# A change to a kernel

A Trainium2 kernel in raw Bass. Each change is traced through the code before it is run; then its result is given, and at the end why.

## The inputs

From the reference program:

~~~python
kernel_name = 'mk_flamingo_gated_d2_seqx_r4_1937d4'
~~~

The reference program's inputs, by name, type and shape:

~~~text
x: float32 [16, 256, 256]
ctx_1024: float32 [16, 77, 256]
mask_1x1xSxS2_fk0: float32 [1, 1, 256, 77]
mask_BxS2_bf0: bool [16, 77]
g_xattn: float32 [2]
g_ffn: float32 [2]
L0_xattn_Wq: float32 [256, 256]
L0_xattn_bq: float32 [256]
L0_xattn_Wk: float32 [256, 256]
L0_xattn_bk: float32 [256]
L0_xattn_Wv: float32 [256, 256]
L0_xattn_bv: float32 [256]
L0_xattn_Wp: float32 [256, 256]
L0_xattn_bp: float32 [256]
L0_ffn_gate_w: float32 [8, 256]
L0_ffn_w1: float32 [8, 256, 256]
L0_ffn_b1: float32 [8, 256]
L0_ffn_w2: float32 [8, 256, 256]
L0_ffn_b2: float32 [8, 256]
L0_ffn_w3: float32 [8, 256, 256]
L0_ffn_b3: float32 [8, 256]
L0_ffn_sw1: float32 [256, 256]
L0_ffn_sb1: float32 [256]
L0_ffn_sw2: float32 [256, 256]
L0_ffn_sb2: float32 [256]
L0_ffn_sw3: float32 [256, 256]
L0_ffn_sb3: float32 [256]
L1_xattn_Wq: float32 [256, 256]
L1_xattn_bq: float32 [256]
L1_xattn_Wk: float32 [256, 256]
L1_xattn_bk: float32 [256]
L1_xattn_Wv: float32 [256, 256]
L1_xattn_bv: float32 [256]
L1_xattn_Wo: float32 [256, 256]
L1_xattn_bo: float32 [256]
L1_xattn_ln1_g: float32 [256]
L1_xattn_ln1_b: float32 [256]
L1_xattn_W1: float32 [256, 1024]
L1_xattn_b1: float32 [1024]
L1_xattn_W2: float32 [1024, 256]
L1_xattn_b2: float32 [256]
L1_xattn_ln2_g: float32 [256]
L1_xattn_ln2_b: float32 [256]
L1_ffn_ln1_g: float32 [256]
L1_ffn_ln1_b: float32 [256]
L1_ffn_w1: float32 [1024, 256]
L1_ffn_b1: float32 [1024]
L1_ffn_ln2_g: float32 [1024]
L1_ffn_ln2_b: float32 [1024]
L1_ffn_w2: float32 [256, 1024]
L1_ffn_b2: float32 [256]
~~~

## The kernel

This version passes the check below. Parts that the changes do not touch are left out, as marked.

~~~python
import numpy as np
from contextlib import ExitStack
import concourse.bass as bass
from concourse import mybir
from concourse.alu_op_type import AluOpType as ALU
F32 = mybir.dt.float32
F32R = mybir.dt.float32r
U8 = mybir.dt.uint8
U32 = mybir.dt.uint32
I32 = mybir.dt.int32
ACT = mybir.ActivationFunctionType
AX = mybir.AxisListType
P = 128
BATCH, SEQ, DIM = 16, 256, 256
# ... lines 15 to 17 left out
HEADS, HD = 16, 16
EXPERTS = 8
KC = DIM // P
TILES = BATCH * SEQ // P
# ... lines 22 to 27 left out
MT = 4
MB = TILES // MT
MN = MT * P
HID = 1024
HC = HID // P
# ... lines 33 to 40 left out
ROUTED = TILES + EXPERTS - 1
SORTED = BT * ROUTED
# ... lines 43 to 53 left out
SHARED = BATCH - LATE
ALL = ROUTED + LATE
HALF = TILES // 2
RINGS = 4
# ... lines 58 to 74 left out
def after(engine, semaphore, value):
    if not (isinstance(value, int) and value <= 0):
        engine.wait_ge(semaphore, value)
class Block:
    def __init__(self, n, parity, half, base=0):
        self.n, self.z, self.half, self.base = n, parity, half, base
        self.count = n + base
    def next(self):
        return Block(self.n + 1, 1 - self.z, self.half + self.z, self.base)
    def last(self):
        return Block(self.n - 1, 1 - self.z, self.half - (1 - self.z), self.base)
def paired_blocks(engine, count, body, base=0, reach=1):
    body(Block(0, 0, 0, base), False, reach)
    with engine.Fori(0, (count - 1 - reach) // 2) as i:
        body(Block(2 * i + 1, 1, i, base), True, reach)
        body(Block(2 * i + 2, 0, i + 1, base), True, reach)
    for n in range(count - reach, count):
        body(Block(n, n % 2, n // 2, base), True, count - 1 - n)
# ... lines 93 to 103 left out
    for w1, w3, w2 in [[i[f"L0_ffn_sw{n}"] for n in (1, 3, 2)]] + [[i[f"L0_ffn_w{n}"][e] for n in (1, 3, 2)] for e in range(EXPERTS)]:
# ... lines 105 to 137 left out
def flamingo_kernel(nc, d, out):
# ... lines 139 to 144 left out
    with root:
        def sb(scope, name, shape, dt=F32):
            return scope.enter_context(nc.sbuf_tensor("s_" + name, shape, dt))
        def sem(name):
            return root.enter_context(nc.semaphore(name))
        x = sb(root, "x", [P, TILES, DIM])
        ident = sb(root, "ident", [P, P])
# ... lines 152 to 158 left out
        gates = sb(root, "gates", [P, 4])
        slots = sb(root, "slots", [P, TILES, 2], U32)
        tokens = sb(root, "tokens", [P, SORTED], U32)
# ... lines 162 to 167 stand in the diff
            ap = ones[:, 0:1]
            for _ in shape[2:]:
                ap = ap.unsqueeze(1)
            return ap.broadcast_to(shape)
        class AttentionSignals:
# ... lines 173 to 217 left out
            y_ps = sem("a_y_ps")
# ... lines 219 to 292 left out
        def split_bias(dve, bias, parts, split, count):
            dve.tensor_tensor(bias[:], bias[:], parts[:].bitcast(F32), ALU.subtract).then_inc(split, 1)
            dve.wait_ge(split, count + 1)
            dve.tensor_scalar(bias[:], bias[:], ident[:, 1:2], None, ALU.mult).then_inc(split, 1)
            dve.wait_ge(split, count + 2)
            dve.scalar_tensor_tensor(parts[:], parts[:].bitcast(F32), ident[:, 0:1], bias[:], ALU.mult, ALU.add).then_inc(split, 1)
        def attention_on_vector(dve, a, z_kept, additive_mask, tail=None, late=None):
            def weight_residue(n):
                part, i = WA_SPLIT[n]
                dve.wait_ge(a.w_round, 3 * a.stage + n + 1)
                dve.tensor_tensor(a.w_lo[:, part].rearrange("p k n -> p (k n)"), a.w_raw[:, i],
                                  a.w_hi[:, part].bitcast(F32).rearrange("p k n -> p (k n)"),
                                  ALU.subtract).then_inc(a.w_split, 1)
# ... lines 306 to 328 left out
            def x_residue(b):
                dve.wait_ge(a.x_round, b.count + 1)
                dve.tensor_tensor(a.x_lo[:].rearrange("p k n -> p (k n)"), a.misc,
                                  a.x_hi[:].bitcast(F32).rearrange("p k n -> p (k n)"),
                                  ALU.subtract).then_inc(a.x_split, 1)
# ... lines 334 to 385 left out
            def residual(b):
                dve.wait_ge(a.y_ps, b.count + 1)
                y = a.misc.rearrange("p (t c) -> p t c", t=BT)
                if a.stage == 0:
                    dve.wait_ge(a.ln_kept, b.count + 1)
                    dve.scalar_tensor_tensor(tiles(b), y, gates[:, 0:1], tiles(b), ALU.mult,
                                             ALU.add).then_inc(a.y_done, 1)
                else:
                    kept = z_kept[:, bass.ds(BT * b.n, BT), :]
                    dve.wait_ge(a.ln_kept, b.count + 1)
                    dve.tensor_tensor(kept, y, kept, ALU.add).then_inc(a.y_done, 1)
# ... lines 397 to 471 left out
            def body(b, behind, ahead):
# ... lines 473 to 521 left out
            final = Block(BATCH - 1, 1, (BATCH - 2) // 2, a.base)
# ... lines 523 to 532 left out
        def attention_on_scalar(act, a, z_kept, ffn_tokens=None, ffn_bias=None, ffn_gelu=None, ffn_rounded=None):
# ... lines 534 to 559 left out
            def exponential(b, j):
# ... lines 561 to 564 left out
                act.activation(tail.rearrange("p (h n) -> p h n", n=TAIL), a.prob[j % 2][:, :, MAIN:], ACT.Exp,
                               scale=HD ** -0.5).then_inc(a.exp_done, 1)
# ... lines 567 to 590 left out
            def body(b, behind, ahead):
# ... lines 592 to 618 left out
            final = Block(BATCH - 1, 1, (BATCH - 2) // 2, a.base)
# ... lines 620 to 636 left out
        def attention_on_tensor(pe, a, last_of_mixture=None, ffn_transpose=None, ffn_up=None):
# ... lines 638 to 665 left out
            def score(b, j):
# ... lines 667 to 673 left out
                for i in range(3):
                    for c in range(2):
                        rows = slice(c * P // 2, (c + 1) * P // 2)
# ... lines 677 to 753 left out
            def body(b, behind, ahead):
# ... lines 755 to 787 left out
            final = Block(BATCH - 1, 1, (BATCH - 2) // 2, a.base)
# ... lines 789 to 801 left out
        def attention_on_gpsimd(pool, a, z_kept, side_job):
# ... lines 803 to 881 left out
            def body(b, behind, ahead):
# ... lines 883 to 1129 left out
        def mixture_on_scalar(act, m, next_loads, next_weights):
            def normed(b):
                act.wait_ge(m.ln_rstd, b.n + 1)
                for t in range(BT):
                    tile = BT * b.n + t
                    last = act.activation(m.xn[:, tile, :], x[:, tile, :], ACT.Identity, bias=m.shift[b.z][:, t:t + 1],
                                          scale=m.rstd[b.z][:, t:t + 1])
# ... lines 1137 to 1167 left out
            def tile_values(g):
                act.wait_ge(m.rows_built, g + 1)
                after(act, m.placed_ps, 2 * (g - RINGS + 1) if g >= RINGS else 0)
                for pair in range(4):
                    for v in range(2):
                        last = act.activation(m.tile_values[g % RINGS][:, pair, v, :], m.tile_hot[g % RINGS][:, pair, :], ACT.Copy,
                                              scale=m.values[:, 2 * g + pair // 2, pair % 2, v:v + 1])
# ... lines 1175 to 1221 left out
            def output(n):
                act.wait_ge(m.y_ps, SHARED + n + 1)
                after(act, m.tile_out[n % 2], 16 * (n // 2))
                for t in range(BT):
                    last = act.activation(m.tile_y[n % 2][:, t, :], m.routed_y_bank[n % 2][:, t], ACT.Copy,
                                          scale=m.tile_weight[:, BT * n + t:BT * n + t + 1])
# ... lines 1228 to 1258 left out
        def mixture_on_vector(dve, m, mask_of_next):
# ... lines 1260 to 1338 left out
            def hot(g):
# ... lines 1340 to 1348 left out
                rows = dve.tensor_tensor(m.row_hot[g % RINGS], m.numbers[:, 0:P].unsqueeze(1).broadcast_to([P, 4, P]),
                                         row.unsqueeze(2).broadcast_to([P, 4, P]), ALU.is_equal)
                if scaled:
                    dve.wait_ge(m.route, count[0])
                    values = m.values[:, 2 * g:2 * (g + 1)].rearrange("p t s v -> p (t s) v")
                    rows = dve.tensor_tensor(m.tile_values[g % RINGS], m.tile_hot[g % RINGS].unsqueeze(2).broadcast_to([P, 4, 2, SORTED]),
# ... lines 1355 to 1379 left out
            def add(b):
                dve.wait_ge(m.y_ps, b.n + 1)
                xb = tiles(b)
# ... lines 1383 to 1491 left out
            def late_add(n):
                dve.wait_ge(m.y_ps, SHARED + n + 1)
                dve.wait_ge(m.y_done, SHARED + n)
                xb = tiles(nth(SHARED + n - ROUTED))
# ... lines 1496 to 1508 left out
        def mixture_on_tensor(pe, m):
# ... lines 1510 to 1624 left out
            def up(g, j):
                z = (g.z + j) % 2
                n = GROUP * g.n + j
                pe.wait_ge(m.up_copied, n + 1)
                pe.wait_ge(m.t_split, n + 1)
                after(pe, m.gated, SHARED + n - 1)
                hi, lo = ([m.up_w[z][:, (2 * k + lower) * MOE_CHUNK:(2 * k + lower + 1) * MOE_CHUNK] for k in range(KC)] for lower in range(2))
                for gate in range(2):
                    for o in range(KC):
                        cut = slice(gate * DIM + o * P, gate * DIM + (o + 1) * P)
                        last = product(pe, m.routed_up_ps[z][:, gate, o], [(hi[k][:, cut], lo[k][:, cut], m.x_hi[z][:, k], m.x_lo[z][:, k])
                                                                          for k in range(KC)])
                last.then_inc(m.up_done, 1)
            def down(g, j):
                z = (g.z + j) % 2
                n = GROUP * g.n + j
                w = weights(g, j)
                hi, lo = (part(w, 2 * KC + lower).rearrange("p (k c) -> p k c", k=KC) for lower in range(2))
                pe.wait_ge(m.chosen_done, n + 1)
                pe.wait_ge(m.h_split, SHARED + n + 1)
                pe.wait_ge(m.y_done, SHARED + n - 1)
                for t in range(BT):
                    tile = slice(t * P, (t + 1) * P)
                    product(pe, m.routed_y_bank[z][:, t], [(m.h_hi[z][:, k, tile], m.h_lo[z][:, k, tile], hi[:, k], lo[:, k])
                                                           for k in range(KC)], stop=False)
                    last = pe.matmul(m.routed_y_bank[z][:, t], m.choice[j][:], m.bias_parts[:, 2 * DIM:], start=False, stop=True)
                last.then_inc(m.y_ps, 1)
# ... lines 1652 to 1657 left out
            def late_up(n):
# ... lines 1659 to 1666 left out
                last.then_inc(m.up_done, 1)
            def late_down(n):
                z = n % 2
                pe.wait_ge(m.h_split, SHARED + n + 1)
# ... lines 1671 to 1676 left out
                last.then_inc(m.y_ps, 1)
# ... lines 1678 to 1707 left out
        class FeedForward(ParameterSignals):
            def __init__(self, scope, w_raw):
# ... lines 1710 to 1720 left out
                self.const_done = sem("f_const_done")
                self.y_sum = sem("f_y_sum")
                self.bn2_done = sem("f_bn2_done")
# ... lines 1724 to 1726 left out
                self.ln2_rstd = sem("f_ln2_rstd")
                self.out_scaled = sem("f_out_scaled")
                self.out_ready = sem("f_out_ready")
                self.x_done = sem("f_x_done")
                self.x1_scaled = sem("f_x1_scaled")
                self.up_done = sem("f_up_done")
                self.gelu_done = sem("f_gelu_done")
                self.h_round = sem("f_h_round")
                self.h_split = sem("f_h_split")
                self.y_ps = sem("f_y_ps")
# ... lines 1737 to 1753 left out
        def ffn_on_scalar(act, f, tail_of_attention):
            ternary_first = Block(0, 0, 0, w.base)
            first = Block(0, 0, 0, f.base)
            def tokens_rounded(b):
                act.wait_ge(f.xt_ps, b.count + 1)
                bank = f.first_xt_bank if isinstance(b.n, int) and b.n == 0 else f.xt_bank
                act.activation(f.x_hi[b.z][:], bank, ACT.Copy).then_inc(f.x_round, 1)
# ... lines 1761 to 1763 left out
            def bias_rounded():
                act.wait_ge(f.small_in, 48)
                act.activation(f.bias_parts[:], f.bias[:], ACT.Copy).then_inc(f.bias_round, 1)
            def gelu(b, m):
                at = HC * b.n + m
                act.wait_ge(f.up_done, at + 1)
                after(act, f.h_split, at - 3)
                act.activation(f.h[m % 4][:], f.up_ps[m % 4], ACT.Gelu,
                               bias=cols[:, COL_FB1 + m:COL_FB1 + m + 1]).then_inc(f.gelu_done, 1)
            def rounded(b, m):
                at = HC * b.n + m
                act.wait_ge(f.gelu_done, at + 1)
                act.activation(f.h_hi[m % 4][:], f.h[m % 4][:], ACT.Copy).then_inc(f.h_round, 1)
            tail_of_attention(first_tokens, bias_rounded, lambda m: gelu(first, m), lambda m: rounded(first, m))
            def body(b, behind, ahead):
                for m in range(HC):
# ... lines 1780 to 1782 left out
                    if m == 3 and not behind:
                        act.activation(f.out_g[:], f.norm2[:, 0], ACT.Copy, scale=gates[:, 1:2])
                        act.activation(f.out_b[:], f.norm2[:, 1], ACT.Copy, scale=gates[:, 1:2]).then_inc(f.const_done, 1)
# ... lines 1786 to 1793 left out
            paired_blocks(act, MB, body, f.base)
        def ffn_on_gpsimd(pool, f):
# ... lines 1796 to 1798 left out
            def norm_2(b):
                pool.wait_ge(f.ln2_stats, b.n + 1)
                pool.tensor_tensor(f.rstd2[:], f.var2[:], neghalf[:, 0:MT], ALU.pow).then_inc(f.ln2_rstd, 1)
            norm_1(Block(0, 0, 0, f.base))
# ... lines 1803 to 1813 stand in the diff
                        pool.wait_ge(a1.pv_ps, UNITS * 2 * BATCH)
                    if m == 1 and not behind:
                        pool.wait_ge(a1.ot_ps, 2 * BATCH)
                    if m == 2 and not behind:
                        pool.wait_ge(a1.y_ps, 2 * BATCH)
                    pool.tensor_tensor(f.h_lo[m % 4][:], f.h[m % 4][:], f.h_hi[m % 4][:].bitcast(F32),
                                       ALU.subtract).then_inc(f.h_split, 1)
            paired_blocks(pool, MB, body, f.base)
            return lambda: norm_2(Block(MB - 1, 1, (MB - 2) // 2, f.base))
# ... lines 1823 to 1850 left out
        def ffn_on_vector(dve, f, tail_of_attention):
            def x_residue(b):
                dve.wait_ge(f.x_round, b.count + 1)
                bank = f.first_xt_bank if isinstance(b.n, int) and b.n == 0 else f.xt_bank
                dve.tensor_tensor(f.x_lo[b.z][:], bank, f.x_hi[b.z][:].bitcast(F32),
                                  ALU.subtract).then_inc(f.x_split, 1)
            def sums(b):
                dve.wait_ge(f.y_ps, b.n + 1)
# ... lines 1859 to 1864 left out
            def stats_2(b):
                dve.wait_ge(f.y_sum, b.n + 1)
                for t in range(MT):
                    last = dve.bn_stats(f.stats2[:, t, :], f.y[:, t])
                last.then_inc(f.bn2_done, 1)
            def aggregate_2(b, covered):
                if not covered:
                    dve.wait_ge(f.bn2_done, b.n + 1)
                for t in range(MT):
                    last = dve.bn_aggr(f.mv2[:, t, :], f.stats2[:, t, :])
                last.then_inc(f.agg2_done, 1)
                dve.wait_ge(f.agg2_done, b.n + 1)
                dve.tensor_scalar(f.var2[:], f.mv2[:, :, 1], EPS, None, ALU.add).then_inc(f.ln2_stats, 1)
            def scale_2(b):
                for t in range(MT):
                    last = dve.scalar_tensor_tensor(f.y[:, t], f.y[:, t], f.mv2[:, t, 0:1], f.out_g[:], ALU.subtract, ALU.mult)
                last.then_inc(f.out_scaled, 1)
            def shift_2(b):
                dve.wait_ge(f.out_scaled, b.n + 1)
                dve.wait_ge(f.ln2_rstd, b.n + 1)
                for t in range(MT):
                    last = dve.scalar_tensor_tensor(f.y[:, t], f.y[:, t], f.rstd2[:, t:t + 1], f.out_b[:], ALU.mult, ALU.add)
                last.then_inc(f.out_ready, 1)
            def residual(b):
                dve.wait_ge(f.out_ready, b.n + 1)
                xb = x[:, bass.ds(MT * b.n, MT), :]
                dve.tensor_tensor(xb, xb, f.y[:], ALU.add).then_inc(f.x_done, 1)
# ... lines 1892 to 1903 left out
            def body(b, behind, ahead):
                if behind:
                    sums(b.last())
# ... lines 1907 to 1914 stand in the diff
                    stats_1(dve, f, b.next())
                if behind:
                    aggregate_2(b.last(), ahead)
                if not ahead:
                    ternary_aggregate(dve, w, ternary_first)
# ... lines 1920 to 1925 stand in the diff
                if not ahead:
                    ternary_norm(dve, w, ternary_first)
                if behind:
                    residual(b.last())
                if not behind:
                    ternary_codes_on_vector(dve, w, lambda: x_residue(b.next()))
                    dve.wait_ge(f.const_done, 1)
                elif ahead:
                    x_residue(b.next())
                if not ahead:
                    ternary_rows_on_vector(dve, w)
                    dve.wait_ge(w.ln_done, ternary_first.count + 1)
                    ternary_stats(dve, w, ternary_first.next())
                    ternary_aggregate(dve, w, ternary_first.next())
                    ternary_residue(dve, w, ternary_first)
            ternary_first = Block(0, 0, 0, w.base)
            paired_blocks(dve, MB, body, f.base)
            final = Block(MB - 1, 1, (MB - 2) // 2, f.base)
            sums(final)
            ternary_norm(dve, w, ternary_first.next())
# ... lines 1946 to 1955 stand in the diff
            def transpose_x(b):
                pe.wait_ge(f.ln_done, b.count + 1)
                after(pe, f.x_split, b.count)
                bank = f.first_xt_bank if isinstance(b.n, int) and b.n == 0 else f.xt_bank
                for k in range(KC):
                    for t in range(MT):
                        last = pe.transpose(bank[:, k, t * P:(t + 1) * P], f.x1[b.z][:, t, k * P:(k + 1) * P], ident[:])
                last.then_inc(f.xt_ps, 1)
            def up(b, m):
                part = slice(m * P, (m + 1) * P)
                pe.wait_ge(f.x_split, b.count + 1)
                after(pe, f.gelu_done, HC * b.n + m - 3)
                product(pe, f.up_ps[m % 4], [(w1[0][:, k, part], w1[1][:, k, part], f.x_hi[b.z][:, k], f.x_lo[b.z][:, k])
                                                for k in range(KC)]).then_inc(f.up_done, 1)
            def down(b, m):
                if m == 0:
                    after(pe, f.y_sum, b.n)
                    for half in range(2):
                        pe.matmul(f.y_ps_bank[:, half].rearrange("p (t c) -> p t c", c=DIM), ones_r[:],
                                  f.bias_parts[:].unsqueeze(1).broadcast_to([P, 2, DIM]), start=True, stop=False,
                                  skip_group_check=True)
                pe.wait_ge(f.h_split, HC * b.n + m + 1)
                for t in range(MT):
                    part = slice(t * P, (t + 1) * P)
                    last = product(pe, f.y_ps_bank[:, t // 2, t % 2 * DIM:(t % 2 + 1) * DIM],
                                   [(f.h_hi[m % 4][:, part], f.h_lo[m % 4][:, part], w2[0][:, m], w2[1][:, m])],
                                   start=False, stop=m == HC - 1)
                if m == HC - 1:
                    last.then_inc(f.y_ps, 1)
            first = Block(0, 0, 0, f.base)
            tail_of_attention(lambda: transpose_x(first), lambda m: up(first, m))
            def body(b, behind, ahead):
                if behind:
                    up(b, 0)
                    up(b, 1)
                for m in range(2, HC):
                    if behind or m > 3:
                        up(b, m)
                    if m == 2 and not behind:
# ... lines 1995 to 2001 stand in the diff
                if not behind:
                    pe.wait_ge(w.size_done, 1)
                    pe.wait_ge(a1.y_done, 2 * BATCH + 1)
                if ahead:
                    transpose_x(b.next())
                down(b, HC - 2)
                down(b, HC - 1)
            paired_blocks(pe, MB, body, f.base)
        class Ternary(ParameterSignals):
            def __init__(self, scope):
# ... lines 2012 to 2042 left out
                self.up_done = sem("r_up_done")
                self.gelu_done = sem("r_gelu_done")
                self.gh_done = sem("r_gh_done")
                self.bn2_done = sem("r_bn2_done")
                self.agg2_done = sem("r_agg2_done")
                self.norm_step = sem("r_norm_step")
                self.rg_done = sem("r_rg_done")
                self.ht_ps = sem("r_ht_ps")
                self.h_round = sem("r_h_round")
                self.h_split = sem("r_h_split")
                self.y_ps = sem("r_y_ps")
                self.centred = sem("r_centred")
                self.x_shift = sem("r_x_shift")
                self.x_done = sem("r_x_done")
            def work_buffers(self, work):
# ... lines 2058 to 2071 left out
                self.stats2 = [sb(work, f"t_stats2{z}", [P, 2, 6]) for z in four]
                self.mv2 = [sb(work, f"t_mv2{z}", [P, 2]) for z in four]
                self.var2 = [sb(work, f"t_var2{z}", [P, 1]) for z in four]
                self.rstd2 = [sb(work, f"t_rstd2{z}", [P, 1]) for z in four]
                self.rg = [sb(work, f"t_rg{z}", [P, 1]) for z in four]
                self.h_hi = [sb(work, f"t_h_hi{z}", [P, HC, P], F32R) for z in two]
# ... lines 2078 to 2084 stand in the diff
        def ternary_weights_on_tensor(pe, w):
            pe.wait_ge(w.sums_done, 1)
            pe.matmul(w.total, ones[:], w.sums[:], start=True, stop=True).then_inc(w.total_ps, 1)
        def ternary_sums_on_vector(dve, w):
            dve.wait_ge(w.raw_in, 32)
            for n in range(2):
                last = dve.tensor_reduce(w.sums[:, n:n + 1], w.raw[:, n], AX.X, ALU.add, apply_absolute_value=True)
            last.then_inc(w.sums_done, 1)
        def ternary_codes_on_vector(dve, w, residue_of_second):
# ... lines 2094 to 2099 left out
            dve.tensor_scalar(w.size[:], w.total, 1.0 / (HID * DIM), 1e-5, ALU.mult, ALU.max).then_inc(w.size_done, 1)
# ... lines 2101 to 2112 left out
            dve.tensor_scalar(w.b1[:], w.b1[:], w.scale[:, 0:1], None, ALU.mult).then_inc(w.scale_done, 1)
# ... lines 2114 to 2129 left out
        def x_rounded(act, w, b):
            act.wait_ge(w.x_affine, KC * (b.n + 1))
            act.activation(w.x_hi[b.z][:], w.xa[:], ACT.Copy).then_inc(w.x_round, 1)
        def ternary_on_scalar(act, w):
            def bias_laid(t):
                act.activation(w.up_ps[:, t % 2].rearrange("p b n -> p (b n)"), w.b1[:], ACT.Copy).then_inc(w.biased, 1)
# ... lines 2136 to 2138 left out
            act.wait_ge(f.y_ps, MB)
            def gelu(b, t):
                at = MT * b.n + t
                act.wait_ge(w.up_done, at + 1)
                after(act, w.gh_done, at - 1)
# ... lines 2144 to 2149 stand in the diff
                after(act, w.y_ps, at - 1)
                act.activation(w.h_hi[t % 2][:], w.ht_bank.rearrange("p b (k n) -> p (b k) n", n=P),
                               ACT.Copy).then_inc(w.h_round, 1)
            def body(b, behind, ahead):
                for t in range(MT):
# ... lines 2155 to 2161 stand in the diff
                    if t >= 1:
                        rounded(b, t - 1)
                    elif behind:
                        rounded(b.last(), MT - 1)
# ... lines 2166 to 2172 stand in the diff
        def ternary_on_gpsimd(pool, w, last_norm_of_ffn):
            def scale_h(b, t):
                at = MT * b.n + t
                pool.wait_ge(w.gelu_done, at + 1)
                after(pool, w.ht_ps, at - 1)
                pool.tensor_tensor(w.gh[t % 2][:], w.h[t % 2][:], w.g2[:], ALU.mult).then_inc(w.gh_done, 1)
            def norm_2(b, t):
                at = MT * b.n + t
                pool.wait_ge(w.agg2_done, at + 1)
                pool.tensor_tensor(w.var2[t][:], w.mv2[t][:, 1:2], eps_tile[:, 0:1], ALU.add).then_inc(w.norm_step, 1)
                pool.wait_ge(w.norm_step, 2 * at + 1)
                pool.tensor_tensor(w.rstd2[t][:], w.var2[t][:], neghalf[:, 0:1], ALU.pow).then_inc(w.norm_step, 1)
                pool.wait_ge(w.norm_step, 2 * at + 2)
                pool.tensor_tensor(w.rg[t][:], w.rstd2[t][:], w.neg_gate[:], ALU.mult).then_inc(w.rg_done, 1)
            def shift(b, half):
                pool.wait_ge(w.ln_done, b.count + 1)
                xb = x[:, bass.ds(MT * b.n + half * MT // 2, MT // 2), :]
                pool.tensor_tensor(xb, xb, w.shift_row[:].unsqueeze(1).broadcast_to([P, MT // 2, DIM]),
                                   ALU.add).then_inc(w.x_shift, 1)
            pool.wait_ge(w.ter_in, 48)
            ternary_inverse_std(pool, w, Block(1, 1, 0, w.base))
# ... lines 2194 to 2200 stand in the diff
                        norm_2(b, t - 1)
                    elif behind:
                        norm_2(b.last(), MT - 1)
                    if t == 0 and ahead and behind:
                        ternary_inverse_std(pool, w, b.next())
                    if t == 1 and not behind:
                        pool.wait_ge(w.rows_done, 2)
                    if t in (1, 2):
                        shift(b, t - 1)
            paired_blocks(pool, MB, body, w.base)
            norm_2(Block(MB - 1, 1, (MB - 2) // 2, w.base), MT - 1)
        def ternary_stats(dve, w, b):
            for t in range(MT):
                last = dve.bn_stats(w.stats1[:, t, :], x[:, bass.ds(MT * b.n + t, 1), :])
            last.then_inc(w.bn_done, 1)
        def ternary_aggregate(dve, w, b):
            if isinstance(b.n, int):
                dve.wait_ge(w.bn_done, b.count + 1)
            for t in range(MT):
                last = dve.bn_aggr(w.mv1[:, t, :], w.stats1[:, t, :])
            last.then_inc(w.agg1_done, 1)
            dve.wait_ge(w.agg1_done, b.n + 1)
            dve.tensor_scalar(w.var1[:], w.mv1[:, :, 1], 1.0 + EPS, EPS * EPS, ALU.mult, ALU.add).then_inc(w.ln_stats, 1)
        def ternary_norm(dve, w, b):
            dve.wait_ge(w.ln_rstd, b.count + 1)
            after(dve, w.xk_ps, KC * b.n)
            for t in range(MT):
                last = dve.tensor_scalar(w.xn[:, t, :], x[:, bass.ds(MT * b.n + t, 1), :].rearrange("p o c -> p (o c)"),
                                         w.mv1[:, t, 0:1], w.rstd1[:, t:t + 1], ALU.subtract, ALU.mult)
            last.then_inc(w.ln_done, 1)
        def ternary_residue(dve, w, b):
# ... lines 2232 to 2244 stand in the diff
                dve.bn_aggr(w.mv2[t][:], w.stats2[t][:].rearrange("p c s -> p (c s)")).then_inc(w.agg2_done, 1)
            def residue(b, t):
                dve.wait_ge(w.h_round, MT * b.n + t + 1)
                dve.tensor_tensor(w.h_lo[t % 2][:], w.ht_bank.rearrange("p b (k n) -> p (b k) n", n=P),
                                  w.h_hi[t % 2][:].bitcast(F32), ALU.subtract).then_inc(w.h_split, 1)
            def residual(b, t):
                at = MT * b.n + t
# ... lines 2252 to 2258 stand in the diff
                    dve.wait_ge(w.x_shift, 2 * b.n + t // 2 + 1)
                xt = x[:, bass.ds(at, 1), :].rearrange("p o c -> p (o c)")
                dve.scalar_tensor_tensor(xt, w.y[:], w.rg[t][:], xt, ALU.mult, ALU.add).then_inc(w.x_done, 1)
            def rows():
                dve.wait_ge(w.rows_ps, 1)
                dve.tensor_copy(w.mean_row[:], w.rows_ps_bank[:, 0])
                dve.tensor_scalar(w.shift_row[:], w.b2[:], gates[:, 3:4], None, ALU.mult).then_inc(w.rows_done, 1)
                dve.wait_ge(w.rows_done, 1)
                dve.scalar_tensor_tensor(w.shift_row[:], w.rows_ps_bank[:, 1], w.gate[:], w.shift_row[:], ALU.mult,
                                         ALU.add).then_inc(w.rows_done, 1)
            def body(b, behind, ahead):
# ... lines 2270 to 2304 stand in the diff
            if k == 0:
                pe.wait_ge(w.ln_done, b.count + 1)
            after(pe, w.x_affine, KC * b.n + k)
            for t in range(MT):
                last = pe.transpose(w.xt_bank[:, t * P:(t + 1) * P], w.xn[:, t, k * P:(k + 1) * P], ident[:])
            last.then_inc(w.xk_ps, 1)
# ... lines 2311 to 2317 stand in the diff
                for c in range(2):
                    n = slice(c * 512, (c + 1) * 512)
                    ps = w.up_ps[:, t % 2, c]
                    for k in range(KC):
# ... lines 2322 to 2328 stand in the diff
                if isinstance(b.n, int) and at == 0:
                    pe.wait_ge(f.y_sum, MB)
                after(pe, w.h_split, at)
# ... lines 2332 to 2344 stand in the diff
                pe.wait_ge(w.x_affine, KC)
                for n in range(2):
                    for k in range(HC):
                        pe.matmul(w.rows_ps_bank[:, n], w.rows_hi[:, n, k], w2[:, k], start=k == 0, stop=False)
                        last = pe.matmul(w.rows_ps_bank[:, n], w.rows_lo[:, n, k], w2[:, k], start=False, stop=k == HC - 1)
                last.then_inc(w.rows_ps, 1)
            pe.wait_ge(w.scale_done, 1)
            def body(b, behind, ahead):
# ... lines 2353 to 2359 stand in the diff
                        transpose_h(b, t - 1)
                    elif behind:
                        transpose_h(b.last(), MT - 1)
# ... lines 2363 to 2366 left out
                    if t >= 2:
                        down(b, t - 2)
                    elif behind:
# ... lines 2370 to 2378 stand in the diff
        normed_scope = root.enter_context(ExitStack())
        sb(normed_scope, "moe_last_place", [P, (EXPERTS + 1) * EXPERT_COLS - 2 * MOE_CHUNK], F32R)
        normed_t = [sb(normed_scope, f"normed_t{z}", [P, MOE_CHUNK]) for z in range(2)]
# ... lines 2382 to 2413 left out
        def _(sp):
# ... lines 2415 to 2422 left out
            def spread(a, b):
                sp.wait_ge(a.k_split, b.count + 1)
                for h in range(HPC):
                    rows = slice(h * HD, (h + 1) * HD)
                    sp.dma_start(a.kd[b.z][rows, :, :, h % (HPC // 2), :].bitcast(F32), a.k_parts[b.z][rows].bitcast(F32)).then_inc(a.kd_in[b.z], 16)
# ... lines 2428 to 2436 left out
            def body(b, behind, ahead):
# ... lines 2438 to 2451 left out
            def body(b, behind, ahead):
# ... lines 2453 to 2470 left out
            for b in range(BATCH):
                sp.wait_ge(w.x_done, BT * (b + 1))
# ... lines 2473 to 2475 left out
        def _(pool):
            pool.memset(ident[:], 0.0).then_inc(pool_const, 1)
# ... lines 2478 to 2491 left out
            def split_moe(b):
# ... lines 2493 to 2496 left out
                pool.tensor_tensor(lo, moe_raw[b.z][:], hi.bitcast(F32), ALU.subtract).then_inc(side_split, 1)
            attention_on_gpsimd(pool, a0, None, split_moe)
            mixture_on_gpsimd(pool, mix)
            def split_ffn(b):
# ... lines 2501 to 2504 left out
                pool.tensor_tensor(ffn_lo[:, part], ffn_raw[b.z][:], ffn_hi[:, part].bitcast(F32),
                                   ALU.subtract).then_inc(side_split, 1)
# ... lines 2507 to 2510 left out
        def _(act):
# ... lines 2512 to 2520 left out
            act.activation(ones_r[:], ones[:], ACT.Copy).then_inc(consts_done, 1)
# ... lines 2522 to 2526 left out
            for n, (part, i) in enumerate(WA_SPLIT):
                act.wait_ge(a0.w_in[i], 16)
                act.activation(a0.w_hi[:, part].rearrange("p k n -> p (k n)"), a0.w_raw[:, i], ACT.Copy).then_inc(a0.w_round, 1)
# ... lines 2530 to 2539 left out
            def second_weights(n):
                part, i = WA_SPLIT[n]
                act.wait_ge(a1.w_in[i], 32)
                act.activation(a1.w_hi[:, part].rearrange("p k n -> p (k n)"), a1.w_raw[:, i], ACT.Copy).then_inc(a1.w_round, 1)
# ... lines 2544 to 2549 left out
        def _(dve):
# ... lines 2551 to 2564 left out
            end_of_ffn = ffn_on_vector(dve, f, lambda tail: attention_on_vector(dve, a1, z_sum, None, tail, late))
# ... lines 2566 to 2583 left out
~~~

## The check

Each version is built for the chip and then run in the instruction-level simulator with its race detector on. The run must end, and the outputs must be finite and agree with the reference within bounds. A version can fail by a data race, a semaphore race, a deadlock, NaN or inf, wrong values, a read of memory that it has not written, or a refusal by the build. The simulator fills memory that was never written with NaN and refuses most reads of bytes that still belong to an earlier tile.

## Change 1, to the kernel above

~~~diff
--- before.py
+++ after.py
@@ -162,6 +162,7 @@
         PSUM = root.enter_context(nc.psum_tensor("PSUM", [P, 8, 512], F32))
         consts_in = sem("consts_in")
         consts_done = sem("consts_done")
+        f_x_biased = sem("f_x_biased")
         pool_const = sem("pool_const")
         gates_done = sem("gates_done")
         def one(shape):
@@ -1803,11 +1804,15 @@
             def body(b, behind, ahead):
                 for m in range(HC):
                     at = HC * b.n + m
-                    if m == 1 and behind:
+                    if m == 2 and behind:
                         norm_2(b.last())
                     if m == 2 and not ahead:
                         ternary_inverse_std(pool, w, Block(0, 0, 0, w.base))
-                    if m == 1 and ahead:
+                    if m == HC - 2 and not ahead:
+                        pool.wait_ge(f.const_done, 1)
+                        xb = x[:, MT * b.n:MT * (b.n + 1), :]
+                        pool.tensor_tensor(xb, xb, f.out_b[:].unsqueeze(1).broadcast_to([P, MT, DIM]), ALU.add).then_inc(f_x_biased, 1)
+                    if m == 2 and ahead:
                         norm_1(b.next())
                     pool.wait_ge(f.h_round, at + 1)
                     if m == 0 and not behind:
@@ -1907,8 +1912,6 @@
                     stats_2(b.last())
                 if not ahead:
                     ternary_stats(dve, w, ternary_first)
-                if not behind:
-                    ternary_sums_on_vector(dve, w)
                 if ahead:
                     if behind:
                         dve.wait_ge(f.bn2_done, b.n)
@@ -1920,6 +1923,8 @@
                 if ahead:
                     aggregate_1(dve, f, b.next())
                     apply_1(dve, f, b.next())
+                if not behind:
+                    ternary_sums_on_vector(dve, w)
                 if behind:
                     scale_2(b.last())
                     shift_2(b.last())
@@ -1946,10 +1951,16 @@
             def last_stats():
                 stats_2(final)
                 aggregate_2(final, False)
-            def last_residual():
-                residual(final)
+            def last_sum():
+                dve.wait_ge(f.out_scaled, MB)
+                dve.wait_ge(f.ln2_rstd, MB)
+                dve.wait_ge(f_x_biased, 1)
+                for t in range(MT):
+                    xt = x[:, MT * final.n + t, :]
+                    last = dve.scalar_tensor_tensor(xt, f.y[:, t], f.rstd2[:, t:t + 1], xt, ALU.mult, ALU.add)
+                last.then_inc(f.x_done, 1)
                 dve.wait_ge(f.x_done, MB)
-            return last_stats, lambda: scale_2(final), lambda: shift_2(final), last_residual
+            return last_stats, lambda: scale_2(final), last_sum
         def ffn_on_tensor(pe, f, tail_of_attention):
             w1 = [both[:, 0:KC * HID].rearrange("p (k n) -> p k n", k=KC) for both in (ffn_hi, ffn_lo)]
             w2 = [both[:, KC * HID:].rearrange("p (k n) -> p k n", k=HC) for both in (ffn_hi, ffn_lo)]
@@ -1995,7 +2006,7 @@
                         up(b, 3)
                         pe.wait_ge(f.bias_split, 3)
                     down(b, m - 2)
-                    if m == HC - 3 and not behind:
+                    if m == HC - 2 and not behind:
                         ternary_weights_on_tensor(pe, w)
                     if m >= HC - KC and not ahead:
                         ternary_transpose(pe, w, Block(0, 0, 0, w.base), m - (HC - KC))
@@ -2078,7 +2089,7 @@
                 self.h_lo = [sb(work, f"t_h_lo{z}", [P, HC, P], F32R) for z in two]
                 self.up_ps = PSUM[:, 0:4, :].rearrange("p (z b) n -> p z b n", z=2)
                 self.ht_bank = PSUM[:, 4:6, :]
-                self.y_bank = PSUM[:, 6, 0:DIM]
+                self.y_bank = [PSUM[:, 6, z * DIM:(z + 1) * DIM] for z in two]
                 self.xt_bank = PSUM[:, 7, :]
                 self.rows_ps_bank = PSUM[:, 6:8, 0:DIM]
                 self.total = PSUM[:, 7, 0:2]
@@ -2144,6 +2155,19 @@
                 after(act, w.bn2_done, at - 1)
                 act.activation(w.h[t % 2][:], w.up_ps[:, t % 2].rearrange("p b n -> p (b n)"), ACT.Gelu,
                                scale=w.size[:, 0:1]).then_inc(w.gelu_done, 1)
+            def last_gelu():
+                act.wait_ge(w.gh_done, MT * MB - 2)
+                act.wait_ge(w.bn2_done, MT * MB - 2)
+                for c in range(2):
+                    act.wait_ge(w.up_done, MT * MB + c)
+                    act.activation(w.h[1][:, c * 512:(c + 1) * 512], w.up_ps[:, 1, c], ACT.Gelu,
+                                   scale=w.size[:, 0:1]).then_inc(w.gelu_done, 1)
+            def last_rounded():
+                act.wait_ge(w.y_ps, MT * MB - 2)
+                for c in range(2):
+                    act.wait_ge(w.ht_ps, MT * MB + c)
+                    act.activation(w.h_hi[1][:, c * HC // 2:(c + 1) * HC // 2], w.up_ps[:, 0, c].rearrange("p (k n) -> p k n", n=P),
+                                   ACT.Copy).then_inc(w.h_round, 1)
             def rounded(b, t):
                 at = MT * b.n + t
                 act.wait_ge(w.ht_ps, at + 1)
@@ -2155,7 +2179,10 @@
                     if t == 3 and ahead:
                         x_affine(act, w, b.next(), 1)
                         x_rounded(act, w, b.next())
-                    gelu(b, t)
+                    if t == MT - 1 and not ahead:
+                        last_gelu()
+                    else:
+                        gelu(b, t)
                     if ahead or t < 2:
                         act.wait_ge(w.gelu_done, MT * b.n + t + 1)
                         bias_laid(t)
@@ -2166,7 +2193,7 @@
                     if t == 2 and ahead:
                         x_affine(act, w, b.next(), 0)
             paired_blocks(act, MB, body, w.base)
-            rounded(Block(MB - 1, 1, (MB - 2) // 2, w.base), MT - 1)
+            last_rounded()
         def ternary_inverse_std(pool, w, b):
             pool.wait_ge(w.ln_stats, b.count + 1)
             pool.tensor_tensor(w.rstd1[:], w.var1[:], neghalf[:, 0:MT], ALU.pow).then_inc(w.ln_rstd, 1)
@@ -2194,7 +2221,8 @@
             pool.wait_ge(f.y_sum, MB)
             def body(b, behind, ahead):
                 for t in range(MT):
-                    scale_h(b, t)
+                    if t < MT - 1 or ahead:
+                        scale_h(b, t)
                     if t == 1 and not behind:
                         last_norm_of_ffn()
                     if t >= 1:
@@ -2232,13 +2260,30 @@
             dve.wait_ge(w.x_round, b.count + 1)
             dve.tensor_tensor(w.x_lo[b.z][:], w.xa[:], w.x_hi[b.z][:].bitcast(F32), ALU.subtract).then_inc(w.x_split, 1)
         def ternary_on_vector(dve, w, end_of_ffn):
-            last_stats, last_scale, last_shift, last_residual = end_of_ffn
+            last_stats, last_scale, last_sum = end_of_ffn
             def stats_2(b, t):
                 at = MT * b.n + t
                 dve.wait_ge(w.gelu_done, at + 1)
                 for c in range(2):
                     last = dve.bn_stats(w.stats2[t][:, c], w.h[t % 2][:, c * 512:(c + 1) * 512])
                 last.then_inc(w.bn2_done, 1)
+            def last_tile(b):
+                t = MT - 1
+                halves = [slice(c * 512, (c + 1) * 512) for c in range(2)]
+                dve.wait_ge(w.ht_ps, MT * MB - 2)
+                for c in range(2):
+                    dve.wait_ge(w.gelu_done, MT * MB + c)
+                    dve.tensor_tensor(w.gh[1][:, halves[c]], w.h[1][:, halves[c]], w.g2[:, halves[c]], ALU.mult).then_inc(w.gh_done, 1)
+                dve.bn_stats(w.stats2[t][:, 0], w.h[1][:, halves[0]])
+                residue(b, t - 1)
+                dve.bn_stats(w.stats2[t][:, 1], w.h[1][:, halves[1]]).then_inc(w.bn2_done, 1)
+                residual(b, t - 2)
+            def last_residues():
+                for c in range(2):
+                    dve.wait_ge(w.h_round, MT * MB + c)
+                    part = slice(c * HC // 2, (c + 1) * HC // 2)
+                    dve.tensor_tensor(w.h_lo[1][:, part], w.up_ps[:, 0, c].rearrange("p (k n) -> p k n", n=P),
+                                      w.h_hi[1][:, part].bitcast(F32), ALU.subtract).then_inc(w.h_split, 1)
             def aggregate_2(b, t):
                 if isinstance(b.n, int):
                     dve.wait_ge(w.bn2_done, MT * b.n + t + 1)
@@ -2252,7 +2297,7 @@
                 dve.wait_ge(w.y_ps, at + 1)
                 dve.wait_ge(w.rg_done, at + 1)
                 after(dve, w.x_done, at)
-                dve.scalar_tensor_tensor(w.y[:], w.mean_row[:], w.mv2[t][:, 0:1], w.y_bank, ALU.mult,
+                dve.scalar_tensor_tensor(w.y[:], w.mean_row[:], w.mv2[t][:, 0:1], w.y_bank[t % 2], ALU.mult,
                                          ALU.subtract).then_inc(w.centred, 1)
                 dve.wait_ge(w.centred, at + 1)
                 if t % 2 == 0:
@@ -2270,35 +2315,37 @@
                 for t in range(MT):
                     if t == 3 and ahead:
                         ternary_residue(dve, w, b.next())
-                    stats_2(b, t)
                     if t == 0 and not behind:
                         last_stats()
+                    if t == MT - 1 and not ahead:
+                        last_tile(b)
+                        continue
+                    stats_2(b, t)
                     if t == 0 and ahead and behind:
                         ternary_stats(dve, w, b.next())
                     if t == 1 and not behind:
-                        rows()
+                        last_scale()
                     if t >= 1:
                         residue(b, t - 1)
                     elif behind:
                         residue(b.last(), MT - 1)
+                    if t == 1 and not behind:
+                        rows()
                     if t == 1 and ahead and behind:
                         ternary_norm(dve, w, b.next())
-                    if t == 2 and not behind:
-                        last_scale()
                     if t >= 2:
                         residual(b, t - 2)
                     elif behind:
                         residual(b.last(), t - 2 + MT)
                     aggregate_2(b, t)
                     if t == 2 and not behind:
-                        last_shift()
-                    if t == 3 and not behind:
-                        last_residual()
+                        last_sum()
                     if t == 0 and ahead and behind:
                         ternary_aggregate(dve, w, b.next())
             paired_blocks(dve, MB, body, w.base)
             final = Block(MB - 1, 1, (MB - 2) // 2, w.base)
-            residue(final, MT - 1)
+            last_residues()
+            aggregate_2(final, MT - 1)
             residual(final, MT - 2)
             residual(final, MT - 1)
         def ternary_transpose(pe, w, b, k):
@@ -2311,7 +2358,7 @@
         def ternary_on_tensor(pe, w):
             w1 = w.code[:, 0].rearrange("p (k n) -> p k n", k=KC)
             w2 = w.code[:, 1].rearrange("p (k n) -> p k n", k=HC)
-            def up(b, t):
+            def up(b, t, last_tile=False):
                 part = slice(t * P, (t + 1) * P)
                 pe.wait_ge(w.x_split, b.count + 1)
                 pe.wait_ge(w.biased, MT * b.n + t + 1)
@@ -2322,7 +2369,8 @@
                         pe.matmul(ps, w.x_hi[b.z][:, k, part], w1[:, k, n], start=False, stop=False, skip_group_check=True)
                         last = pe.matmul(ps, w.x_lo[b.z][:, k, part], w1[:, k, n], start=False, stop=k == KC - 1,
                                          skip_group_check=True)
-                last.then_inc(w.up_done, 1)
+                    if c == 1 or last_tile:
+                        last.then_inc(w.up_done, 1)
             def transpose_h(b, t):
                 at = MT * b.n + t
                 pe.wait_ge(w.gh_done, at + 1)
@@ -2332,13 +2380,23 @@
                 for k in range(HC):
                     last = pe.transpose(w.ht_bank[:, k // 4, k % 4 * P:(k % 4 + 1) * P], w.gh[t % 2][:, k * P:(k + 1) * P], ident[:])
                 last.then_inc(w.ht_ps, 1)
-            def down(b, t):
+            def transpose_last_h():
+                pe.wait_ge(w.gelu_done, MT * MB - 1)
+                for c in range(2):
+                    pe.wait_ge(w.gh_done, MT * MB + c)
+                    for k in range(HC // 2):
+                        at = (c * HC // 2 + k) * P
+                        last = pe.transpose(w.up_ps[:, 0, c, k * P:(k + 1) * P], w.gh[1][:, at:at + P], ident[:])
+                    last.then_inc(w.ht_ps, 1)
+            def down(b, t, last_tile=False):
                 at = MT * b.n + t
                 pe.wait_ge(w.h_split, at + 1)
-                after(pe, w.x_done, at)
+                after(pe, w.x_done, at - 1)
                 for k in range(HC):
-                    pe.matmul(w.y_bank, w.h_hi[t % 2][:, k], w2[:, k], start=k == 0, stop=False)
-                    last = pe.matmul(w.y_bank, w.h_lo[t % 2][:, k], w2[:, k], start=False, stop=k == HC - 1)
+                    if last_tile and k == HC // 2:
+                        pe.wait_ge(w.h_split, at + 2)
+                    pe.matmul(w.y_bank[t % 2], w.h_hi[t % 2][:, k], w2[:, k], start=k == 0, stop=False)
+                    last = pe.matmul(w.y_bank[t % 2], w.h_lo[t % 2][:, k], w2[:, k], start=False, stop=k == HC - 1)
                 last.then_inc(w.y_ps, 1)
             def rows():
                 pe.wait_ge(w.rows_split, 1)
@@ -2353,7 +2411,7 @@
                 for t in range(MT):
                     if t == 3 and ahead:
                         ternary_transpose(pe, w, b.next(), 1)
-                    up(b, t)
+                    up(b, t, not ahead and t == MT - 1)
                     if t == 1 and not behind:
                         rows()
                     if t >= 1:
@@ -2370,9 +2428,9 @@
                         down(b.last(), t - 2 + MT)
             paired_blocks(pe, MB, body, w.base)
             final = Block(MB - 1, 1, (MB - 2) // 2, w.base)
-            transpose_h(final, MT - 1)
+            transpose_last_h()
             down(final, MT - 2)
-            down(final, MT - 1)
+            down(final, MT - 1, True)
         weight_scope = root.enter_context(ExitStack())
         moe_w = sb(weight_scope, "moe_w", [P, (EXPERTS + 1) * EXPERT_COLS], F32R)
         weight_scope.close()
~~~

### Trace

**1. Inventory, in diff order.**
- New semaphore `f_x_biased`.
- FFN on Pool: `norm_2` and `norm_1` move from m==1 to m==2. The last block adds `out_b` into x tiles 28..31.
- FFN on Vector: `ternary_sums_on_vector` moves below `apply_1`. `shift_2(final)` and `residual(final)` merge into `last_sum`.
- PE: `ternary_weights_on_tensor` moves from m=5 to m=6 of block 0.
- `w.y_bank` becomes two halves of PSUM bank 6.
- ACT: `last_gelu` and `last_rounded` work in halves (`gelu_done`, `h_round`, banks 0..3).
- Pool skips `scale_h` for tile 31.
- Vector: `last_tile` and `last_residues` are new. Within the body, `last_stats`, `last_scale`, `rows` and `last_sum` move.
- PE: `up` and `down` take `last_tile`. `transpose_last_h` targets banks 0 and 1. `down` waits `x_done` at-1 instead of at.

**2. Pool reorder.** MB=8, HC=8. Could delaying the norms to m==2 deadlock? The m=1 pass needs `h_round`, which comes from ACT's gelu and PE's up(b,1). PE issues up(b,0) and up(b,1) first in a middle block, and neither needs `norm_2(b.last())` or `norm_1(b.next())`. In block 0, Vector posts the statistics for `norm_1` before its moved sums. No cycle appears.

**3. Moved sums.** In block 0 the sums follow `apply_1`, which needs Pool's m=2 norm, which in turn needs h_round only up to 2. PE waits `sums_done` at m=6, and Vector's codes wait for the total afterwards. PE's transpose_x(b.next()) still follows `size_done`. FFN bank assignments are left out, but w.total stays ahead of that same wait.

**4. The x bias.** At n=7, m=6 Pool writes x[28:32]. Earlier reads by Vector's statistics and normalisation are behind ln_done, transpose, x_split, up, gelu and h_round 62, which Pool has already awaited. `const_done` covers `out_b`. `last_sum` waits `f_x_biased` 1, `ln2_rstd` 8 and `out_scaled` 8 (seven in the FFN plus `last_scale`). The sum is y*rstd + (x + out_b), which is the same value apart from rounding. `final.n` is an int, and each operand is in SBUF.

**5. rows() after residue.** Previously Vector read `rows_ps_bank` before residue(0,0), so h_split 1 covered that read. Now the order is residue(0,0), then `rows()`. PE's transpose_h(0,1) asks for h_split 1, and down(0,0) asks for h_split 1 with x_done -1 (skipped). Neither covers the rows reads of bank 6, columns 0..255. Four lines before `if t >= 2: down` are left out; a wait on `rows_done` may stand there. This suspicion stays open on that ground.

**6. The split y bank.** `y_bank[z] = PSUM[:, 6, z*DIM:(z+1)*DIM]`, where DIM=256 fp32 is 1 KiB, so both halves fill a single 2 KiB bank 6. Does anything keep PE's write of one half apart from Vector's read of the other? First instance, block 0:
- Vector t=2: stats_2(0,2), then residue(0,1), which posts h_split 2. Then residual(0,0) waits y_ps 1 and rg_done 1, reads `w.y_bank[0]`, and later posts x_done 1.
- PE t=3: ternary_transpose(1,1) waits x_affine 3, from ACT. up(0,3) waits x_split 25 and biased 4. transpose_h(0,2) waits gh_done 3 (Pool) and h_split 2. down(0,1) waits h_split 2 and `after(pe, w.x_done, 0)`, which is no wait. It then writes `y_bank[1]`.

h_split 2 comes before residual(0,0) on Vector, and no listed wait reaches x_done 1. The write and the read are unordered.

**7. Steady state.** For at=9: down waits h_split 10 and x_done 8, so tile 7's read is over. Vector's residual for tile 8 comes after the residue that posts h_split 10, so it may be reading half 0 while PE writes half 1. The old line waited x_done 9, which excluded this. The same holds at the end: down(30) waits x_done 29 while residual(29) must post 30.

**8. Do disjoint columns save it?** The Trainium skill's PSUM page says a TensorE write with a VectorE read on one bank and quadrant collides even at disjoint columns; it raises an error and the reader mostly gets wrong data. Both accesses cover all 128 partitions, so all quadrants are shared. The has_written clear by `start=True` is harmless to tile at-1, whose accumulation is already closed by `y_ps`. The collision is not closed.

**9. Last tile, increments on gh_done.** Pool posts 31 for tiles 0..30, and Vector posts 32 and 33 in `last_tile`. Is Vector's first increment after Pool's 31st? Vector waits ht_ps 30 and gelu_done 32. ht_ps 30 needs gh_done 30. gelu_done 32 needs gh_done 30, bn2_done 30 and up_done 32, and PE issues up(7,3) before transpose_h(7,2), which is what awaits gh_done 31. Vector's residual(7,0) needs rg_done 29, which Pool posts at t=1, before scale_h(7,2). Nothing printed orders them. PE's wait for 31 can be met by Vector's increment while gh[0] is still being written: a second fault, a semaphore race.

**10. The remaining tail.** `last_gelu` overwrites h[1] after gh_done 30 and bn2_done 30, which are tile 29's readers. `transpose_last_h` writes banks 0 and 1 after gelu_done 31, the tile 30 read of up_ps[:,0]; bias_laid no longer runs there. `last_rounded` overwrites h_hi[1] after y_ps 30. `last_residues` inherits that through h_round 32. down(31) waits h_split 32, then 33 at k=4. The gelu_done, up_done, ht_ps, h_round and h_split totals all reach 33. bn2_done ends at 32, which suits aggregate_2(31). No hang is seen in these counts.

**11. Weighing.** Two faults stand. The bank 6 conflict between PE's `down` and Vector's `residual` begins in ternary block 0 and recurs for nearly each tile. The gh_done race sits in tile 31, far later. The rows question would also be a data race in block 0. The forecast is a data race, specifically a PSUM bank conflict on bank 6; the gh_done semaphore race is the alternative if disjoint halves of a bank are tolerated.

Verdict before the run: it fails with a data race (chance of passing: 9 in 100).

### Result

The version failed with a data race.

~~~text
PsumBankConflict: PSUM bank conflict (core 0): PE WRITE(PSUM) and the earlier DVE READ(PSUM) both use PSUM bank 6, partitions 0-31, and nothing orders them: the earlier instruction is DVE instruction #1836 and engine PE is only synchronized with DVE instructions through #1835.
Prior Instruction I-6787 : DVE TensorScalarPtr wait:S[r_rg_done]>=1 out=[dt.float32@s_t_y_set:[[256, 128], [1, 256]]] in=[dt.float32@s_t_mean_row_set:[[256, 128], [1, 256]], dt.float32@s_t_mv20_set:[[2, 128], [1, 1]], dt.float32@PSUM_set+3072:[[4096, 128], [1, 256]]] op0=AluOpType.mult reverse0=False op1=AluOpType.subtract reverse1=False apply_transpose=False is_tensor_scalar_addr=False is_scalar_tensor_tensor=True is_tensor_tensor_scan=False negate_second_output=False  update:S[r_centred]++1
Current Instruction I-11790 :  PE Matmult wait:S[r_h_split]>=2 out=[dt.float32@PSUM_set+3328:[[4096, 128], [1, 256]]] in=[dt.float32r@s_t_code_set+2048:[[4096, 128], [1, 256]], dt.float32r@s_t_h_hi1_set:[[1024, 128], [1, 128]]] start_tensor_calc=True stop_tensor_calc=False tile_size=(128, 128) tile_position=(0, 0) 
~~~

## Trying a fix

Steps 6 to 8 found it: DVE #1836 reads `y_bank[0]` at PSUM+3072, while PE, synchronized through #1835, writes `y_bank[1]` at +3328, both bank 6. `down` must await tile at-1's read, which `centred` reports. Step 9's `gh_done` race needs Vector to await 31.

~~~diff
--- before.py
+++ after.py
@@ -2272,4 +2272,5 @@
                 halves = [slice(c * 512, (c + 1) * 512) for c in range(2)]
                 dve.wait_ge(w.ht_ps, MT * MB - 2)
+                dve.wait_ge(w.gh_done, MT * MB - 1)
                 for c in range(2):
                     dve.wait_ge(w.gelu_done, MT * MB + c)
@@ -2392,5 +2393,5 @@
                 at = MT * b.n + t
                 pe.wait_ge(w.h_split, at + 1)
-                after(pe, w.x_done, at - 1)
+                after(pe, w.centred, at)
                 for k in range(HC):
                     if last_tile and k == HC // 2:
~~~

`centred` reaches `at` when the reads of tiles 0 to at-1 are over, so bank 6 has one user at a time, and `down` still need not await the addition into x. Pool's 31st `gh_done` needs only `gelu_done` 31, `ht_ps` 29 and earlier Vector work, so the new wait should not deadlock. The remaining risk is the rest of the tail, unreached by this run, and the moved `rows()`, though `down(0,0)` came first without a report. Chance of passing: 82 in 100.

The patched version passed the check.

The run confirms that the waits order bank 6 and that the tail and the moved `rows()` pass the check; the patched version was not run on a chip. The patch cures the fault. It gives up the overlap of `down` with the previous tile's read, so the two halves of `w.y_bank` no longer gain anything over one. The added `gh_done` wait was not tested alone, so its need is not proven by a run.

## Why change 1 failed

The rule comes from the Trainium skill's PSUM page: a TensorE write and a VectorE read in one bank and quadrant collide even at disjoint columns. Before the change, `after(pe, w.x_done, at)` kept `down` behind the previous tile's read; the wait for `at - 1` leaves that read open. On a chip, an overlap in time raises the collision error and mostly gives the reader wrong data, so this is harmful there (not run).

The trace in hindsight. Steps 6 and 8 decided it, and they hold: the first finds the pair of accesses with no wait between them, the second supplies the same-bank rule.

Step 9's second fault was not reported by the first run, which stopped in ternary block 0. The patched version orders Vector's first `gh_done` increment after Pool's 31st, so its pass does not show whether the check would have reported that fault.

Step 5 rested on left-out lines. The first run reported no conflict for `down(0, 0)`, which writes bank 6 on PE before `down(0, 1)`, and the patched version passed without a new wait for `rows()`. The order there likely comes from those unseen lines. Step 3 left the FFN banks unseen, and the patched version passed with the moved sums in place.

To carry over. When a PSUM buffer is double-buffered and the writer's wait is relaxed by one tile, compute bank numbers: two column halves of one bank, on partitions of the same quadrant, still need every PE write ordered against the other engine's read.
